# A change to a kernel

A Trainium2 kernel in raw Bass. Each change is traced through the code before it is run; then its result is given, and at the end why.

## The inputs

From the reference program:

~~~python
kernel_name = 'mk_macaron_d2_jaxref_r8_d2c130'
~~~

The reference program's inputs, by name, type and shape:

~~~text
L0_attn_x: float32 [8, 512, 128]
L0_attn_W_in: float32 [400, 128]
L0_attn_conv_w: float32 [384, 4]
L0_attn_conv_b: float32 [384]
L0_attn_A_param: float32 [16]
L0_attn_dt_bias: float32 [16]
L0_attn_W_out: float32 [128, 128]
L0_ffn_w_gate: float32 [8, 128]
L0_ffn_W1: float32 [8, 128, 512]
L0_ffn_b1: float32 [8, 512]
L0_ffn_W2: float32 [8, 512, 128]
L0_ffn_b2: float32 [8, 128]
L1_attn_W_q: float32 [128, 128]
L1_attn_W_k: float32 [128, 128]
L1_attn_W_v: float32 [128, 128]
L1_ffn_wqkv: float32 [2, 128, 1536]
L1_ffn_q_scale: float32 [2, 64]
L1_ffn_k_scale: float32 [2, 64]
L1_ffn_wo: float32 [2, 512, 128]
L1_ffn_ln_g: float32 [2, 128]
L1_ffn_ln_b: float32 [2, 128]
L1_ffn_w1: float32 [2, 128, 682]
L1_ffn_b1: float32 [2, 682]
L1_ffn_w2: float32 [2, 341, 128]
L1_ffn_b2: float32 [2, 128]
~~~

## The kernel

This version passes the check below. Parts that the changes do not touch are left out, as marked.

~~~python
import math
from contextlib import ExitStack
import numpy as np
import concourse.bass as bass
from concourse import mybir
F32 = mybir.dt.float32
F32R = mybir.dt.float32r
BF16 = mybir.dt.bfloat16
ALU = mybir.AluOpType
ACT = mybir.ActivationFunctionType
AX = mybir.AxisListType
P = 128
NB = 8
T = 512
TT = T // P
# ... lines 16 to 26 left out
MC = 3
# ... lines 28 to 31 left out
HALVES = 2
# ... lines 33 to 35 left out
HTILE = 40
NTILE = HALVES * HTILE
RING = 4
# ... lines 39 to 46 left out
SS_SCALE = 65536.0
# ... lines 48 to 52 left out
START = 1
class Phase(ExitStack):
    def __init__(self, nc):
        super().__init__()
        self.nc, self.sems, self.from_zero = nc, [], []
        self.callback(self.clear)
    def sem(self, name):
        self.sems.append(self.nc.alloc_semaphore(name=name))
        return self.sems[-1]
    def zero_sem(self, name):
        self.from_zero.append(self.nc.alloc_semaphore(name=name))
        return self.from_zero[-1]
    def block(self):
        engines = (self.nc.tensor, self.nc.scalar, self.nc.vector, self.nc.gpsimd)
        for i, s in enumerate(self.sems):
            engines[i % len(engines)].sem_inc(s, START)
        self.nc.all_engine_barrier()
        return self.enter_context(self.nc.Block())
    def clear(self):
        if self.sems or self.from_zero:
            self.nc.clear_and_free_semaphores(self.sems + self.from_zero)
            self.nc.all_engine_barrier()
# ... lines 75 to 86 left out
def store_phase(nc, m, out):
    with Phase(nc) as c:
        xout = c.enter_context(nc.sbuf_tensor("out_tokens", [P, NB * TT, P], F32))
        turned = c.sem("out_turned")
        ready = c.sem("out_ready")
        written = c.sem("out_written")
        block = c.enter_context(nc.Block())
        dst = out.rearrange("b (t p) d -> p (b t) d", p=P)
        @block.tensor
        def _(pe):
            for b in range(NB):
                if b >= 2:
                    pe.wait_ge(ready, b - 1)
                for t in range(TT):
                    col = b * T + t * P
                    tr = pe.transpose(m.ps[:, b % 2, t * P:(t + 1) * P], m.x[:, col:col + P], m.ident[:])
                tr.then_inc(turned, 1)
        @block.scalar
        def _(act):
            for b in range(NB):
                act.wait_ge(turned, b + 1)
                act.activation(xout[:, b * TT:(b + 1) * TT, :].rearrange("p t d -> p (t d)"),
                               m.ps[:, b % 2, :], ACT.Copy).then_inc(ready, 1)
        @block.sync
        def _(sp):
            for b in range(NB):
                sp.wait_ge(ready, b + 1)
                sp.dma_start(dst[:, b * TT:(b + 1) * TT, :], xout[:, b * TT:(b + 1) * TT, :]).then_inc(written, 16)
            sp.wait_ge(written, 16 * NB)
class Norm:
    def __init__(self, nc, c, m, name, cb, vb, shift=False, switch=False):
        self.m, self.cb, self.vb, self.shift, self.switch = m, cb, vb, shift, switch
        sb = lambda n: c.enter_context(nc.sbuf_tensor(f"{name}_{n}", [P, T], F32))
        self.xs, self.sq, self.rstd, self.out = sb("xs"), sb("sq"), sb("rstd"), sb("xn")
        sem = lambda n: c.sem(f"{name}_{n}")
# ... lines 122 to 128 left out
    def take(self, eng, n, src, b, after=None):
# ... lines 130 to 135 left out
    def centre(self, pe, n, src=None):
        if src is None:
            pe.wait_ge(self.taken, START + (n + 1) * (1 + self.shift))
        pe.wait_ge(self.normed, START + n)
        pe.matmul(self.m.ps[:, self.cb, :], self.m.center[:], self.xs[:] if src is None else src, start=True,
                  stop=True).then_inc(self.centred, 1)
# ... lines 142 to 145 left out
    def variance(self, pe, n):
        pe.wait_ge(self.squared, START + n + 1)
        pe.wait_ge(self.logged, START + n)
        pe.matmul(self.m.ps[:, self.vb, :], self.m.mean_of[:], self.sq[:], start=True, stop=True).then_inc(self.varied, 1)
    def scale(self, act, n):
# ... lines 151 to 154 left out
        act.activation(self.rstd[:], self.m.ps[:, self.vb, :], ACT.Ln, bias=self.m.eps[:, 0:1]).then_inc(self.logged, 1)
        act.wait_ge(self.logged, START + n + 1)
        act.activation(self.rstd[:], self.rstd[:], ACT.Exp, scale=-0.5).then_inc(self.scaled, 1)
    def norm(self, dve, n, out=None):
        dve.wait_ge(self.scaled, START + n + 1)
        dve.tensor_tensor(self.out[:] if out is None else out, self.m.ps[:, self.cb, :], self.rstd[:],
                          ALU.mult).then_inc(self.normed, 1)
def held(nc, engine, table, lo, n, top):
    return nc.values_load_multi_w_load_instructions(
        table[0:1, bass.ds(lo, n)], engines=(engine,), min_val=0, max_val=top,
# ... lines 165 to 171 stand in the diff
    GROUPS = [(0, 1), (1, NH_SEQ), (NH_SEQ, NB)]
    HALF = GROUPS.index((NH_SEQ, NB))
    AT = [sum((hi - lo) * TT * NE + NE for lo, hi in GROUPS[:i]) for i in range(len(GROUPS))]
    MOST = max(hi - lo for lo, hi in GROUPS) * TT
    group_of = [i for i, (lo, hi) in enumerate(GROUPS) for b in range(lo, hi)]
    first = app == 0
    with Phase(nc) as c:
        name = f"moe{app}"
        sb = lambda n, s, d=F32: c.enter_context(nc.sbuf_tensor(f"{name}_{n}", s, d))
        sem = lambda n: c.sem(f"{name}_{n}")
        xs = sb("xs", [P, RING, GROUP, WIDE])
        goal = sb("goal", [P, NTILE + GROUP], mybir.dt.uint32)
        xh, xl = sb("xh", [P, 2, GROUP, P], F32R), sb("xl", [P, 2, GROUP, P], F32R)
        bench = sb("bench", [P, NB * T])
        pre = bench[:, :2 * T].rearrange("p (i t) -> p i t", i=2)
# ... lines 187 to 189 left out
        x_turned, xh_done, split, up_done, biased = (sem(n) for n in ("x_turned", "xh_done", "split", "up_done", "biased"))
        y_copied, aimed = sem("y_copied"), sem("aimed")
        scattered = [c.zero_sem(f"{name}_scattered{h}") for h in range(HALVES)]
        gelued, g_turned, gh_done, gl_done, down_done, y_done = (
            sem(n) for n in ("gelued", "g_turned", "gh_done", "gl_done", "down_done", "y_done"))
        x_in = [sem(f"x_in{i}") for i in range(RING)]
# ... lines 196 to 215 left out
        tails = sb("tails", [1, HALVES, NE], mybir.dt.int32)
        turned, kept, scored, meaned, squared, logged, deviated = (
            sem(n) for n in ("turned", "kept", "scored", "meaned", "squared", "logged", "deviated"))
# ... lines 219 to 224 stand in the diff
                    for k in range(TOP)]
            raw2 = [xs[:].rearrange("q r t d -> q (r t d)")[:, :NE // 2 * T], sb("raw_w2", [P, NE // 2 * T])[:]]
            raw2 = [t.rearrange("q (e k d) -> q e k d", k=HC, d=P) for t in raw2]
# ... lines 228 to 234 left out
        block = c.block()
# ... lines 236 to 239 left out
        def source(b):
            if first:
                return tokens[:, b * TT:(b + 1) * TT, :]
            return m.ps[:, b % TURNS, :].rearrange("p (t d) -> p t d", d=P)
        @block.tensor
        def _(pe):
            def turn(b):
                if first:
                    pe.wait_ge(tok_in[b], START + 16)
                    if b >= TURNS:
                        pe.wait_ge(kept, START + b - TURNS + 1)
                elif b >= TURNS:
                    pe.wait_ge(normed, START + b - TURNS + 1)
                for t in range(TT):
                    col = b * T + t * P
                    tr = pe.transpose(m.ps[:, b % TURNS, t * P:(t + 1) * P], tokens[:, b * TT + t, :] if first else m.x[:, col:col + P],
                                      m.ident[:])
                tr.then_inc(turned, 1)
            def score(b):
# ... lines 259 to 261 left out
                if i >= len(LB):
                    pe.wait_ge(peeled, START + i - len(LB) + 1)
# ... lines 264 to 268 left out
            def ranks(i):
# ... lines 270 to 272 left out
                if i >= len(PB):
                    pe.wait_ge(indexed, START + i - len(PB) + 1)
# ... lines 275 to 281 left out
            def turn_x(i, k):
                pe.wait_ge(x_in[k % RING], START + 16 * GROUP * (i + k // RING + 1))
                pe.wait_ge(split, START + RING * i + k)
                for t in range(GROUP):
                    tr = pe.transpose(m.ps[:, XB, t * P:(t + 1) * P], xs[:, k % RING, t, :P], m.ident[:])
                tr.then_inc(x_turned, 1)
            def up(i, q, e):
                if q % GROUP == 0:
                    pe.wait_ge(split, START + RING * i + q // GROUP + 1)
                pe.wait_ge(biased, START + ROUND * i + q - 1)
# ... lines 292 to 296 left out
            def turn_g(i, q):
                pe.wait_ge(gelued, START + ROUND * i + q + 1)
                pe.wait_ge(gl_done, START + ROUND * i + q - 1)
                for k in range(HC):
                    tr = pe.transpose(m.ps[:, GB[q % 2], k * P:(k + 1) * P], g[:, q % 2, k, :], m.ident[:])
                tr.then_inc(g_turned, 1)
            def down(i, q, e):
                pe.wait_ge(gl_done, START + ROUND * i + q + 1)
# ... lines 305 to 322 left out
            if first:
                pe.wait_ge(gate_in, START + 32)
                pe.matmul(m.ps[:, CB, :NE], m.center[:], w.gate[:], start=True, stop=True).then_inc(gate_done, 1)
# ... lines 326 to 352 left out
            with pe.Fori(0, NR - 1) as b:
                round_of(b + 1)
            es = held(nc, mybir.EngineType.PE, route.owner, NTILE, GROUP, NE - 1)
            turn_g(NR - 1, ROUND - 2)
            down(NR - 1, ROUND - 3, es[GROUP - 3])
# ... lines 358 to 363 stand in the diff
                if not first:
                    return
                act.wait_ge(turned, START + b + 1)
                act.activation(m.x[:, b * T:(b + 1) * T], m.ps[:, b % TURNS, :], ACT.Copy).then_inc(kept, 1)
            def deviations(b):
                act.wait_ge(meaned, START + b + 1)
                for t in range(TT):
                    at = b * TT + t
                    sq = act.activation(squares[b % NH_SEQ][:, t, :], source(b)[:, t, :], ACT.Square, bias=nmean[:, at:at + 1],
                                        accum_out=spread[:, at:at + 1])
                sq.then_inc(squared, 1)
            def scales(i):
                at = by_tile(*GROUPS[i])
                act.wait_ge(squared, START + GROUPS[i][1])
                act.activation(spread_log[:, at], spread[:, at], ACT.Ln, bias=m.eps[:, 0:1], scale=1.0 / P).then_inc(logged, 1)
                act.wait_ge(logged, START + i + 1)
                act.activation(rstd[:, at], spread_log[:, at], ACT.Exp, scale=-0.5).then_inc(deviated, 1)
# ... lines 381 to 383 left out
            def double(b):
                act.wait_ge(normed, START + b + 1)
                act.activation(route.xt[:, 1, b, :, :P], route.xt[:, 0, b, :, :P], ACT.Copy).then_inc(doubled, 1)
            def weight_uppers():
                for i, e in enumerate(parts):
                    act.wait_ge(w1_in[i], START + 16)
                    act.activation(w.w1h[:, e, :], raw1_of(e), ACT.Copy).then_inc(hi_done, 1)
                    act.wait_ge(w2_in[i], START + 16 * PART)
                    act.activation(w.w2[:, e, :, 0, :], raw2_of(e), ACT.Copy).then_inc(hi_done, 1)
# ... lines 393 to 402 left out
            if first:
                act.wait_ge(gate_done, START + 1)
                act.activation(w.gate_c[:], m.ps[:, CB, :NE], ACT.Copy).then_inc(gate_kept, 1)
# ... lines 406 to 429 left out
            def keep_x(i, k):
                act.wait_ge(x_turned, START + RING * i + k + 1)
                act.activation(xh[:, k % 2, :, :].rearrange("p t d -> p (t d)"), m.ps[:, XB, :], ACT.Copy).then_inc(xh_done, 1)
            def gelu(i, q):
                act.wait_ge(biased, START + ROUND * i + q + 1)
                act.wait_ge(g_turned, START + ROUND * i + q - 1)
                act.activation(g[:, q % 2, :, :].rearrange("p k d -> p (k d)"), pre[:, q % 2, :], ACT.Gelu).then_inc(gelued, 1)
            def upper(i, q):
                act.wait_ge(g_turned, START + ROUND * i + q + 1)
                act.wait_ge(down_done, START + ROUND * i + q - 1)
                act.activation(gh[:, q % 2, :, :].rearrange("p k d -> p (k d)"), m.ps[:, GB[q % 2], :],
                               ACT.Copy).then_inc(gh_done, 1)
# ... lines 442 to 450 left out
            round_of(0, first=True)
            with act.Fori(0, NR - 1) as b:
# ... lines 453 to 458 stand in the diff
            def step(ins_, wait=True):
                ins_.then_inc(chain, 1)
# ... lines 461 to 463 left out
            def means(b):
# ... lines 465 to 467 left out
                else:
                    dve.wait_ge(turned, START + b + 1)
                step(dve.tensor_reduce(sums[:, at], source(b), AX.X, ALU.add))
                dve.tensor_scalar(nmean[:, at], sums[:, at], -1.0 / P, None, ALU.mult).then_inc(meaned, 1)
            def gates(i):
# ... lines 473 to 477 left out
                step(dve.tensor_tensor(z, m.ps[:, LB[i % len(LB)], lo * TT * NE:hi * TT * NE].rearrange("p (t e) -> p t e", e=NE),
# ... lines 479 to 624 left out
            def keep_x(i, k):
                dve.wait_ge(xh_done, START + RING * i + k + 1)
                dve.tensor_copy(goal[:, bass.ds(ROUND * i + GROUP * k, GROUP)], xs[:, k % RING, :, P]).then_inc(aimed, 1)
                dve.tensor_tensor(xl[:, k % 2, :, :].rearrange("p t d -> p (t d)"), m.ps[:, XB, :],
                                  xh[:, k % 2, :, :].rearrange("p t d -> p (t d)"), ALU.subtract).then_inc(split, 1)
            def bias(i, q, e):
                dve.wait_ge(up_done, START + ROUND * i + q + 1)
                dve.wait_ge(gelued, START + ROUND * i + q - 1)
                dve.tensor_tensor(pre[:, q % 2, :], m.ps[:, UB[q % 2], :], w.b1[:, bass.ds(e * T, T)], ALU.add).then_inc(biased, 1)
            def lower(i, q):
                dve.wait_ge(gh_done, START + ROUND * i + q + 1)
                dve.tensor_tensor(gl[:, q % 2, :, :].rearrange("p k d -> p (k d)"), m.ps[:, GB[q % 2], :],
                                  gh[:, q % 2, :, :].rearrange("p k d -> p (k d)"), ALU.subtract).then_inc(gl_done, 1)
# ... lines 638 to 644 left out
            def round_of(i, first=False):
                es = held(nc, mybir.EngineType.DVE, route.owner, ROUND * i, ROUND + GROUP, NE - 1)
                for q in range(ROUND):
                    if q >= 4 or not first:
                        keep_y(*((i, q - 4) if q >= 4 else (i - 1, ROUND + q - 4)), es[q])
                    bias(i, q, es[q + GROUP])
# ... lines 651 to 657 left out
            with dve.Fori(0, NR - 2) as b:
                round_of(b + 2)
            es = held(nc, mybir.EngineType.DVE, route.owner, NTILE, GROUP, NE - 1)
            keep_y(NR - 1, ROUND - 4, es[0])
            lower(NR - 1, ROUND - 2)
            keep_y(NR - 1, ROUND - 3, es[1])
# ... lines 664 to 669 stand in the diff
                pool.indirect_dma_start(
                    x_sorted[:, :], bass.IndirectOffsetOnAxis(ap=route.index[:, n, k, t:t + 1], axis=0),
                    route.xt[:, k, n, t, :], None).then_inc(scattered[n // NH_SEQ], 16)
# ... lines 673 to 678 left out
            for i, (lo, hi) in enumerate(GROUPS[:HALF]):
# ... lines 680 to 705 left out
        def _(sp):
            def load(n, at):
                if n == HTILE // GROUP:
                    sp.wait_ge(scattered[1], 16 * TOP * TT * (NB - NH_SEQ))
                    sp.wait_ge(m.tail_out[1], 16 * NE * (app + 1))
                if n >= RING:
                    sp.wait_ge(x_turned, START + n - RING + 1)
                    sp.wait_ge(aimed, START + n - RING + 1)
                for t in range(GROUP):
                    sp.dma_start(xs[:, n % RING, t, :], x_sorted[bass.ds(at[t], P), :]).then_inc(x_in[n % RING], 16)
            def rows_of(n):
                return held(nc, mybir.EngineType.SP, route.rows, GROUP * (n + 1), GROUP, ROWS - P)
            def results(h):
                for i in range(ROUND):
                    sp.wait_ge(y_out[i], 16 * len(range(i, HTILE * (h + 1), ROUND)))
                for n in range(h * NH_SEQ, (h + 1) * NH_SEQ):
                    sp.dma_start(route.yg[:, n, :, :, :].rearrange("q k t d -> q (k t) d"),
                                 y_tokens[n * TOP * T:(n + 1) * TOP * T, :].rearrange("(s p) d -> p s d", p=P)).then_inc(m.y_in[n], 16)
            LAST = NTILE // GROUP
            if first:
                sp.dma_start(m.ident[:], consts["ident"]).then_inc(ident_in, 16)
                for b in range(NB):
                    sp.dma_start(tokens[:, b * TT:(b + 1) * TT, :], x_in_hbm[b].rearrange("(t p) d -> p t d", p=P)).then_inc(tok_in[b], 16)
                for i, e in enumerate(parts):
# ... lines 730 to 748 left out
            sp.wait_ge(m.tail_out[0], 16 * NE * (app + 1))
            for n in range(LAST + RING):
                load(n, rows_of(n))
            results(0)
# ... lines 753 to 796 stand in the diff
    route.index, route.share = sb("index", [P, NB, TOP, TT], mybir.dt.uint32), sb("share", [P, NB, TOP, TT])
    route.owner, route.rows = sb("owner", [1, NTAB + GROUP], mybir.dt.int32), sb("rows", [1, NTAB + GROUP], mybir.dt.int32)
    route.pool = sb("pool", [P, PAIRS // P * WIDE])
    route.yg = route.pool[:, :PAIRS].rearrange("q (n k t d) -> q n k t d", n=NB, k=TOP, d=P)
    route.xt = route.pool[:].rearrange("q (k n t d) -> q k n t d", k=TOP, n=NB, d=WIDE)
    return route
def moe_weights(nc, c):
    w = Mem()
    sb = lambda n, s, d=F32: c.enter_context(nc.sbuf_tensor(n, s, d))
# ... lines 806 to 810 left out
def ssm_phase(nc, m, ins, route):
    with Phase(nc) as c:
        sb = lambda n, s, d=F32: c.enter_context(nc.sbuf_tensor(f"ssm_{n}", s, d))
        sem = lambda n: c.sem(f"ssm_{n}")
# ... lines 815 to 817 left out
        XB = [4, 5]
# ... lines 819 to 840 left out
        rn_ready, yb_done, out_done, x_done, y_kept = sem("rn_ready"), sem("yb_done"), sem("out_done"), sem("x_done"), sem("y_kept")
        rnormed, raw_done, cx_done, cum_done = sem("rnormed"), sem("raw_done"), sem("cx_done"), sem("cum_done")
        block = c.block()
# ... lines 844 to 848 left out
        def _(sp):
            for t, n in LOADS:
                sp.dma_start(t[:], ins[n]).then_inc(ins_in, 16)
            sp.wait_ge(zeroed, START + 1)
            sp.dma_start(w_dt[:, P - NH:P], ins["ssm_w_dt"]).then_inc(ins_in, 16)
            for t, n in LATE_LOADS:
                sp.dma_start(t[:], ins[n]).then_inc(late_in, 16)
        ALL_IN = 16 * (len(LOADS) + 1)
        @block.gpsimd
        def _(pool):
            pool.memset(w_dt[:], 0.0).then_inc(zeroed, 1)
            pool.memset(raw[:, :, 0:3], 0.0).then_inc(zeroed, 1)
        @block.tensor
        def _(pe):
# ... lines 863 to 898 left out
            for b in range(NB + 1):
# ... lines 900 to 903 left out
                if b > 0:
                    pe.wait_ge(yb_done, START + b)
                    if b > 2:
                        pe.wait_ge(x_done, START + b - 2)
                    pe.matmul(m.ps[:, 2 + b % 2, :], w_out[:], yb[:, (b - 1) % 2, :], start=True, stop=True).then_inc(out_done, 1)
        @block.scalar
        def _(act):
            def softplus(i):
                act.wait_ge(absd, START + 2 - i)
                act.activation(ez[:, i, :], az[:, i, :], ACT.Exp, scale=-1.0).then_inc(exped, 1)
                act.wait_ge(exped, START + 2 - i)
                act.activation(lz[:, i, :], ez[:, i, :], ACT.Ln, bias=1.0).then_inc(logged, 1)
            def decays(i):
                act.wait_ge(cum_done, START + 2 - i)
                act.activation(fall[:, i, :], cum[:, i, :], ACT.Exp, scale=-1.0).then_inc(curves, 1)
                act.activation(grow[:, i, :], cum[:, i, :], ACT.Exp).then_inc(curves, 1)
            act.preload_act_table_set(EXP_LN)
            for b in range(NB):
                ln.square(act, b)
                ln.scale(act, b)
                if b == 0:
                    act.wait_ge(conved, START + 3)
                    act.wait_ge(zeroed, START + 2)
                    for k in range(3):
                        act.activation(raw[:, k, 3:], m.ps[:, CONV + k, :], ACT.Copy).then_inc(raw_done, 1)
# ... lines 929 to 935 left out
        def _(dve):
# ... lines 937 to 1003 left out
            for b in range(NB + 1):
# ... lines 1005 to 1009 left out
                if b > 0:
                    dve.wait_ge(out_done, START + b)
                    xb = m.x[:, (b - 1) * T:b * T]
                    dve.tensor_tensor(xb, m.ps[:, 2 + b % 2, :], xb, ALU.add).then_inc(x_done, 1)
EXP_LN = "natural_log_exp_and_others"
GELU = "gelu_and_others"
def entry_phase(nc, m, app):
    with Phase(nc) as c:
        WAYS = 4
        lns = [Norm(nc, c, m, f"entry{app}_{i}", 2 * i, 2 * i + 1) for i in range(WAYS)]
        block = c.block()
        @block.tensor
        def _(pe):
            for b in range(NB + 2):
                if b < NB:
                    lns[b % WAYS].centre(pe, b // WAYS, m.x[:, b * T:(b + 1) * T])
                if b >= 2:
                    lns[(b - 2) % WAYS].variance(pe, (b - 2) // WAYS)
        @block.scalar
        def _(act):
            act.preload_act_table_set(EXP_LN)
            for b in range(NB + 2):
                if b < NB:
                    lns[b % WAYS].square(act, b // WAYS)
                if b >= 2:
                    lns[(b - 2) % WAYS].scale(act, (b - 2) // WAYS)
        @block.vector
        def _(dve):
            for b in range(NB):
                lns[b % WAYS].norm(dve, b // WAYS, m.u[:, b * T:(b + 1) * T])
def gated_weights(nc, c, m):
    ws = []
    sb = lambda n, s, d=F32: c.enter_context(nc.sbuf_tensor(n, s, d))
    m.both_bf, m.masks = sb("both_bf", [P, P], BF16), sb("masks_bf", [P, 2, T], BF16)
    m.tiny, m.unscale = sb("tiny", [P, 1]), sb("unscale", [P, 2])
    for l in range(2):
# ... lines 1046 to 1048 left out
        w.w1h, w.w1l = sb(f"w1_h{l}", [P, 2 * HID], F32R), sb(f"w1_l{l}", [P, 2 * HID], F32R)
        w.w2 = sb(f"w2_{l}", [P, MC, P])
        w.bias, w.b2 = sb(f"w1_bias{l}", [P, 2 * MC]), sb(f"b2_{l}", [P, 1])
# ... lines 1052 to 1068 stand in the diff
        block = c.block()
        REST = 16 * (3 + 2 * 4)
        @block.sync
        def _(sp):
            for l in range(2):
                sp.dma_start(raws[:, l, :], ins["L1_ffn_wqkv"][l]).then_inc(raw_in[l], 16)
                sp.dma_start(raw1s[:, l, :], ins["L1_ffn_w1"][l]).then_inc(raw_in[l], 16)
            for l, w in enumerate(ws):
# ... lines 1077 to 1082 stand in the diff
        def _(pool):
            def weights(l):
                w, raw, raw1 = ws[l], raws[:, l, :], raw1s[:, l, :]
                pool.wait_ge(raw_in[l], START + 32)
                pairs = [(raw, w.h[:].rearrange("p k t -> p (k t)"), w.l[:].rearrange("p k t -> p (k t)"))]
                done = split_weights(pool, pairs, steps[l], START)
                pool.wait_ge(rest_in, START + REST)
                pool.tensor_tensor(w.tables[:], w.tables[:], scales[:, l, :, :].unsqueeze(1).to_broadcast([P, TT, 4, DH]),
                                  ALU.mult).then_inc(steps[l], 1)
                pool.wait_ge(biased, START + l + 1)
                pool.tensor_scalar(raw1, raw1, lnw[:, l, 0:1], None, ALU.mult).then_inc(steps[l], 1)
                pool.wait_ge(steps[l], done + 2)
                split_weights(pool, [(raw1, w.w1h[:], w.w1l[:])], steps[l], done + 2)
            weights(1)
            pool.wait_ge(extras_in, START + 16)
# ... lines 1098 to 1119 stand in the diff
                pairs = [(raw, w.h[:].rearrange("p k t -> p (k t)"), w.l[:].rearrange("p k t -> p (k t)"))]
                done = split_weights(dve, pairs, steps[l], START)
                dve.wait_ge(rest_in, START + REST)
                dve.tensor_tensor(w.tables[:], w.tables[:], scales[:, l, :, :].unsqueeze(1).to_broadcast([P, TT, 4, DH]),
                                  ALU.mult).then_inc(steps[l], 1)
                dve.wait_ge(biased, START + l + 1)
                dve.tensor_scalar(raw1, raw1, lnw[:, l, 0:1], None, ALU.mult).then_inc(steps[l], 1)
                dve.wait_ge(steps[l], done + 2)
                split_weights(dve, [(raw1, w.w1h[:], w.w1l[:])], steps[l], done + 2)
            def bias(l):
                dve.wait_ge(biased, START + l + 1)
                dve.tensor_tensor(ws[l].bias[:], m.ps[:, WB, l * 2 * MC:(l + 1) * 2 * MC], b1[:, l, :], ALU.add)
            dve.memset(m.ps[:, WB, :4 * MC], 0.0).then_inc(cleared, 1)
            dve.memset(m.tiny[:], 2.0 ** -64)
            dve.memset(m.unscale[:, 0:1], 8 * math.log(2.0) + math.log(8.0))
            dve.memset(m.unscale[:, 1:2], 8 * math.log(2.0))
            dve.memset(m.u[:, NB * T:], 0.0)
            for k in range(2):
# ... lines 1138 to 1155 stand in the diff
                pe.wait_ge(rest_in, START + REST)
                pe.wait_ge(cleared, START + 1)
                pe.wait_ge(raw_in[l], START + 32)
                for i in range(2 * MC):
                    lo = (i // MC) * HID + (i % MC) * MW
                    n = min(MW, HID - (i % MC) * MW)
# ... lines 1162 to 1184 stand in the diff
            act.dma_start(lnw[:], ins["ln_w"]).then_inc(rest_in, 16)
            act.dma_start(b1[:], ins["b1_gated"]).then_inc(rest_in, 16)
            for w in ws:
                act.dma_start(w.tables[:], ins["rotary"]).then_inc(rest_in, 16)
            act.dma_start(raw_masks[:], ins["masks"]).then_inc(extras_in, 16)
            act.preload_act_table_set(EXP_LN)
            for n in range(1, NB + 2):
                if n <= NB:
                    lns[(n - 1) % WAYS].square(act, (n - 1) // WAYS)
                if n >= 2:
                    lns[(n - 2) % WAYS].scale(act, (n - 2) // WAYS)
def macaron_phase(nc, m, app, ws, route):
    A, K, S, O, V, F, G = 0, 1, 2, 4, 5, 6, 7
# ... lines 1198 to 1205 left out
    with Phase(nc) as c:
        name = f"mac{app}"
        sb = lambda n, s, d=F32: c.enter_context(nc.sbuf_tensor(f"{name}_{n}", s, d))
        sem = lambda n: c.sem(f"{name}_{n}")
# ... lines 1210 to 1212 left out
        turned = spare[:, :4 * T].rearrange("q (i k t) -> q i k t", i=2, k=2)
# ... lines 1214 to 1226 left out
        taken, hi_done, split = sem("taken"), sem("hi_done"), sem("split")
# ... lines 1228 to 1239 left out
        up_done, gelued, gated, down_done, f_added, x_done = (
            sem("up_done"), sem("gelued"), sem("gated"), sem("down_done"), sem("f_added"), sem("x_done"))
        block = c.block()
# ... lines 1243 to 1246 left out
        def _(pe):
            def project(k, j, t, lay, which):
# ... lines 1249 to 1259 left out
                if which == 1 and t % 2 == 0:
                    pe.wait_ge(split, START + 2 * j + t // 2 + 1)
# ... lines 1262 to 1266 left out
            def turn_qk(k, t):
# ... lines 1268 to 1272 left out
                for which, kept, done in ((1, kt_kept, k_turned), (0, qt_kept, q_turned)):
                    if not live(k + 1):
                        pe.wait_ge(kept, START + k)
                    for p in range(HP):
                        tr = pe.transpose(m.ps[:, A + which, p * P:(p + 1) * P], qkn[:, t % 2, which, p * P:(p + 1) * P], m.ident[:])
                    tr.then_inc(done, 1)
# ... lines 1279 to 1304 left out
            def turn_probs(n, r):
# ... lines 1306 to 1308 left out
                for p in range(HP):
                    tr = pe.transpose(m.ps[:, S + r, p * P:(p + 1) * P], probs[:, r, p, :], m.ident[:])
                tr.then_inc(pt_done[r], 1)
# ... lines 1312 to 1334 left out
            def centre(j):
                if not there(j):
                    return
                pe.wait_ge(f_taken, START + 2 * (j + 1))
                if there(j - 1):
                    pe.wait_ge(gated, START + MC * (j - 1) + 2)
                pe.matmul(m.ps[:, F, :], m.center[:], fs[:], start=True, stop=True).then_inc(f_centred, 1)
            def variance(j):
                if not there(j):
                    return
                pe.wait_ge(f_squared, START + j + 1)
                pe.wait_ge(gated, START + MC * j)
                pe.matmul(m.ps[:, G, :], m.mean_of[:], fq[:], start=True, stop=True).then_inc(f_varied, 1)
# ... lines 1348 to 1407 left out
        def _(act):
# ... lines 1409 to 1414 left out
            def scale(k):
# ... lines 1416 to 1419 left out
                act.activation(rn[:], ss[:], ACT.Ln, bias=m.tiny[:, 0:1], scale=SS_SCALE).then_inc(ss_logged, 1)
                act.wait_ge(ss_logged, START + k + 1)
                act.activation(rn[:], rn[:], ACT.Exp, scale=-0.5, bias=m.unscale[:, 1:2]).then_inc(rn_done, 1)
            def keep_v(k, j, t):
# ... lines 1424 to 1430 left out
                act.activation(v[:, t, :, :].rearrange("q h d -> q (h d)"), m.ps[:, V, :], ACT.Copy).then_inc(v_kept, 1)
            def keep_kt(k, t):
# ... lines 1433 to 1437 left out
                act.activation(kt[:, :, WIN + t * P:WIN + (t + 1) * P], m.ps[:, K, :].rearrange("q (p k) -> q p k", k=P),
                               ACT.Copy).then_inc(kt_kept, 1)
            def exps(k, r):
# ... lines 1441 to 1444 left out
                for p in range(HP):
                    e = act.activation(probs[:, r, p, :], m.ps[:, S + r, p * P:(p + 1) * P], ACT.Exp,
                                       bias=nmax[:, r, p:p + 1], accum_out=psum[:, r, p:p + 1])
# ... lines 1448 to 1471 left out
            def gelu(j, lay, i):
# ... lines 1473 to 1477 left out
                act.activation(gate[:width[i], i, :], m.ps[:width[i], (F, G, V)[i], :], ACT.Gelu,
                               bias=w.bias[:width[i], MC + i:MC + i + 1]).then_inc(gelued, 1)
# ... lines 1480 to 1645 left out
        def _(pool):
# ... lines 1647 to 1688 left out
            def add(k):
                if not live(k):
                    return
                pool.wait_ge(rotated, START + k + 1)
                pool.wait_ge(normed, START + k)
                pool.tensor_tensor(sums[:], turned[:, 0, :, :], turned[:, 1, :, :], ALU.add).then_inc(added, 1)
            def norm(k, t):
                if not live(k):
                    return
                pool.wait_ge(clipped, START + k + 1)
                pool.wait_ge(added, START + k + 1)
                if live(k - 2):
                    pool.wait_ge(q_turned, START + k - 1)
                    pool.wait_ge(k_turned, START + k - 1)
                pool.tensor_tensor(qkn[:, t % 2, :, :].rearrange("q k (h d) -> q k h d", d=DH),
                                   sums[:].rearrange("q k (h d) -> q k h d", d=DH),
                                   rc[:].unsqueeze(3).to_broadcast([P, 2, NHD, DH]), ALU.mult).then_inc(normed, 1)
            def share(k, r):
# ... lines 1707 to 1717 left out
            def item(i, lay=None):
                for t in range(NT):
# ... lines 1720 to 1734 left out
                    if t == 0 and there(i - 1):
                        settle(n)
                        if there(i + 1):
                            pool.wait_ge(split, START + 2 * (i + 1) + 1)
# ... lines 1739 to 1761 left out
        def _(sp):
            def even(j, t):
                k = j * NT + t
                sp.wait_ge(v_kept, START + k + 1)
                sp.wait_ge(pv_done, PV_BASE + k - NT + 1)
                if t > 0:
                    sp.dma_start(v_even[:P // 2, t, :, :], v[P // 2:, t - 1, :, :]).then_inc(v_copied[t], 16)
                sp.dma_start(v_even[P // 2:, t, :, :], v[:P // 2, t, :, :]).then_inc(v_copied[t], 16)
            sp.wait_ge(zeroed, START + 2)
            with sp.Fori(0, NI) as j:
                for t in range(NT):
                    even(j, t)
            for t in range(NT):
                sp.wait_ge(v_copied[t], START + V_MOVES[t] * NI)
def global_phase(nc, m, ins):
    with Phase(nc) as c:
        sb = lambda n, s, d=F32: c.enter_context(nc.sbuf_tensor(f"glob_{n}", s, d))
        sem = lambda n: c.sem(f"glob_{n}")
# ... lines 1780 to 1786 left out
        w_in, steps, hi_done, split, projected = sem("w_in"), sem("steps"), sem("hi_done"), sem("split"), sem("projected")
        squared, v_kept, ss_done, ss_logged, rn_done = sem("squared"), sem("v_kept"), sem("ss_done"), sem("ss_logged"), sem("rn_done")
        k_scaled, q_scaled, feated, x_done = sem("k_scaled"), sem("q_scaled"), sem("feated"), sem("x_done")
        block = c.block()
        Q, K, V, SS = 2, 3, 4, 5
        @block.sync
        def _(sp):
            sp.dma_start(raw[:], ins["qkv_global"]).then_inc(w_in, 16)
        @block.gpsimd
        def _(pool):
            ln.take(pool, 0, m.x, 0)
            ln.take(pool, 1, m.x, 1)
            with pool.Fori(0, NB) as b:
                ln.take(pool, b + 2, m.x, b + 2)
        @block.tensor
        def _(pe):
            ln.centre(pe, 0)
            ln.variance(pe, 0)
            ln.centre(pe, 1)
            with pe.Fori(0, NB) as b:
                ln.variance(pe, b + 1)
                pe.wait_ge(split, START + b + 1)
                for k in (1, 0, 2):
                    if k == Q - 2:
                        pe.wait_ge(q_scaled, START + b)
                    if k == K - 2:
                        pe.wait_ge(k_scaled, START + b)
                    if k == V - 2:
                        pe.wait_ge(v_kept, START + b)
                    mm3(pe, m.ps[:, Q + k, :], (wh[:, k, :], wl[:, k, :]), (xh[:], xl[:])).then_inc(projected, 1)
                for i in (1, 0):
                    pe.wait_ge(squared, START + 2 * b + 2 - i)
                    pe.wait_ge(ss_logged, START + 2 * b)
                    pe.matmul(m.ps[:, SS + i, :], ones[:], squares[:, i, :], start=True, stop=True).then_inc(ss_done, 1)
                ln.centre(pe, b + 2)
        @block.scalar
        def _(act):
            act.preload_act_table_set(EXP_LN)
            ln.square(act, 0)
            ln.scale(act, 0)
            ln.square(act, 1)
            with act.Fori(0, NB) as b:
                ln.scale(act, b + 1)
                for i in (1, 0):
                    act.wait_ge(projected, START + 3 * b + 2 - i)
                    act.wait_ge(ss_done, START + 2 * b)
                    act.activation(squares[:, i, :], m.ps[:, Q + i, :], ACT.Square).then_inc(squared, 1)
                act.wait_ge(projected, START + 3 * b + 3)
                act.wait_ge(feated, START + b)
                act.activation(v[:], m.ps[:, V, :], ACT.Copy).then_inc(v_kept, 1)
                for i in (1, 0):
                    act.wait_ge(ss_done, START + 2 * b + 2 - i)
                    act.wait_ge(k_scaled, START + b)
                    act.wait_ge(q_scaled, START + b)
                    act.activation(rn[:, i, :], m.ps[:, SS + i, :], ACT.Ln, bias=m.tiny[:, 0:1],
                                   scale=SS_SCALE).then_inc(ss_logged, 1)
                    act.wait_ge(ss_logged, START + 2 * b + 2 - i)
                    act.activation(rn[:, i, :], rn[:, i, :], ACT.Exp, scale=-0.5,
                                   bias=m.unscale[:, 1:2]).then_inc(rn_done, 1)
                ln.square(act, b + 2)
        @block.vector
        def _(dve):
            def halves(n):
# ... lines 1850 to 1853 left out
                dve.tensor_tensor(xl[:], ln.out[:], xh[:], ALU.subtract).then_inc(split, 1)
# ... lines 1855 to 1859 left out
            with dve.Fori(0, NB) as b:
                dve.wait_ge(split, START + b + 1)
# ... lines 1862 to 1870 left out
                dve.wait_ge(x_done, START + b)
# ... lines 1872 to 1876 left out
                dve.scalar_tensor_tensor(out=seq(m.x, b), in0=qn[:], scalar=feat[:, 0:1], in1=seq(m.x, b),
                                         op0=ALU.mult, op1=ALU.add).then_inc(x_done, 1)
IDENT = np.eye(P, dtype=np.float32)
def constants():
# ... lines 1881 to 1889 left out
    k["before"] = np.tile((e[None, :] < e[:, None]).astype(np.float32), (P, 1, 1))
# ... lines 1891 to 1915 left out
    scale = (base[None, :] ** power[:, None]).astype(f32)
    cos, sin = np.cos(freqs), np.sin(freqs)
    tab = []
    for sc, by in ((scale, f32(8.0)), (1.0 / scale, f32(1.0))):
# ... lines 1920 to 1923 left out
def build(nc, ins, out):
    with ExitStack() as c:
        m = Mem()
        sb = lambda n, s, d=F32: c.enter_context(nc.sbuf_tensor(n, s, d))
        m.x = sb("x", [P, (NB + 2) * T])
        m.ident, m.center, m.mean_of = sb("ident", [P, P]), sb("center", [P, P]), sb("mean_of", [P, P])
        m.eps, m.before = sb("eps", [P, 1]), sb("before", [P, NE, NE])
        m.ps = c.enter_context(nc.psum_tensor("banks", [P, 8, T], F32))
# ... lines 1932 to 1937 left out
        route = moe_route(nc, c)
        far = c.enter_context(Phase(nc))
        m.tail_out, m.y_in = [far.zero_sem(f"tail_out{h}") for h in range(HALVES)], [far.zero_sem(f"y_in{n}") for n in range(NB)]
# ... lines 1941 to 1953 stand in the diff
            macaron_phase(nc, m, 1, ws, route)
        store_phase(nc, m, out)
# ... lines 1956 to 1985 left out
USED = ["L0_attn_x", "L0_ffn_W1", "L0_ffn_W2", "gate_t", "b1_flat", "b2_flat", "before", "base0", "steps", "ids", "order", "low", "ident", "center",
# ... lines 1987 to 1989 left out
def kernel(**inputs):
# ... lines 1991 to 1996 left out
    ins = {n: nc.dram_tensor(f"in_{n}", a[n].shape, mybir.dt.from_np(a[n].dtype), kind="ExternalInput").ap() for n in USED}
# ... lines 1998 to 2001 left out
~~~

## The check

Each version is built for the chip and then run in the instruction-level simulator with its race detector on. The run must end, and the outputs must be finite and agree with the reference within bounds. A version can fail by a data race, a semaphore race, a deadlock, NaN or inf, wrong values, a read of memory that it has not written, or a refusal by the build. The simulator fills memory that was never written with NaN and refuses most reads of bytes that still belong to an earlier tile.

## Change 1, to the kernel above

~~~diff
--- before.py
+++ after.py
@@ -165,7 +165,7 @@
         skip_runtime_bounds_check_because="the table is made of counts that the shapes bound")[1]
 def moe_phase(nc, m, app, w, route, x_sorted, y_tokens, x_in_hbm, consts):
     XB, UB, GB, YB = 0, [1, 2], [3, 4], [5, 6]
-    TURNS, LB, PB, CB = 4, (4, 7), (5, 6), 6
+    TURNS, LB, PB, CB, BACK = 4, (4, 7), (5, 6), 6, (7, 0)
     ROUND = RING * GROUP
     NR = NTILE // ROUND
     PART = 2
@@ -219,6 +219,8 @@
         peeled, exped, selected, ranked, indexed, normed, doubled = (
             sem(n) for n in ("peeled", "exped", "selected", "ranked", "indexed", "normed", "doubled"))
         tailed, tabled, marked, chain = sem("tailed"), sem("tabled"), sem("marked"), sem("chain")
+        acc = pre.rearrange("p i (t d) -> p i t d", d=P)
+        first_done, summed, back, x_done = sem("first_done"), sem("summed"), sem("back"), sem("x_done")
         if first:
             tokens = bench[:].rearrange("p (s d) -> p s d", d=P)
             raw1 = [route.xt[:, k, NH_SEQ:, :, :].rearrange("q n t d -> q (n t d)")[:, :NE // 2 * T].rearrange("q (e t) -> q e t", t=T)
@@ -358,6 +360,14 @@
             turn_g(NR - 1, ROUND - 1)
             down(NR - 1, ROUND - 2, es[GROUP - 2])
             down(NR - 1, ROUND - 1, es[GROUP - 1])
+            pe.wait_ge(split, START + RING * NR + 1)
+            for n in range(NB):
+                pe.wait_ge(summed, START + n + 1)
+                if n >= len(BACK):
+                    pe.wait_ge(x_done, START + n - len(BACK) + 1)
+                for t in range(TT):
+                    tr = pe.transpose(m.ps[:, BACK[n % 2], t * P:(t + 1) * P], acc[:, n % 2, t, :], m.ident[:])
+                tr.then_inc(back, 1)
         @block.scalar
         def _(act):
             def keep(b):
@@ -453,6 +463,14 @@
                 round_of(b + 1)
             upper(NR - 1, ROUND - 2)
             upper(NR - 1, ROUND - 1)
+            act.wait_ge(gl_done, START + NTILE)
+            for n in range(NB):
+                act.wait_ge(m.y_in[n], 16 * (app + 1))
+                if n >= 2:
+                    act.wait_ge(back, START + n - 1)
+                for t in range(TT):
+                    fd = act.activation(acc[:, n % 2, t, :], route.yg[:, n, 0, t, :], ACT.Copy, scale=route.share[:, n, 0, t:t + 1])
+                fd.then_inc(first_done, 1)
         @block.vector
         def _(dve):
             count = [0]
@@ -664,6 +682,20 @@
             lower(NR - 1, ROUND - 1)
             keep_y(NR - 1, ROUND - 2, es[2])
             keep_y(NR - 1, ROUND - 1, es[3])
+            def add(n):
+                dve.wait_ge(back, START + n + 1)
+                xb = m.x[:, n * T:(n + 1) * T]
+                dve.tensor_tensor(xb, m.ps[:, BACK[n % 2], :], xb, ALU.add).then_inc(x_done, 1)
+            for n in range(NB):
+                dve.wait_ge(m.y_in[n], 16 * (app + 1))
+                dve.wait_ge(first_done, START + n + 1)
+                for t in range(TT):
+                    sm = dve.scalar_tensor_tensor(out=acc[:, n % 2, t, :], in0=route.yg[:, n, 1, t, :], scalar=route.share[:, n, 1, t:t + 1],
+                                                  in1=acc[:, n % 2, t, :], op0=ALU.mult, op1=ALU.add)
+                sm.then_inc(summed, 1)
+                if n >= 1:
+                    add(n - 1)
+            add(NB - 1)
         @block.gpsimd
         def _(pool):
             def send_x(n, k, t):
@@ -753,44 +785,6 @@
             results(1)
             for k in range(RING):
                 sp.wait_ge(x_in[k], START + 16 * GROUP * (NTILE // ROUND + 1))
-def combine_phase(nc, m, app, route):
-    with Phase(nc) as c:
-        name = f"moe{app}c"
-        sb = lambda n, s: c.enter_context(nc.sbuf_tensor(f"{name}_{n}", s, F32))
-        sem = lambda n: c.sem(f"{name}_{n}")
-        acc = sb("acc", [P, 2, TT, P])
-        first_done, summed, turned, x_done = sem("first_done"), sem("summed"), sem("turned"), sem("x_done")
-        block = c.block()
-        @block.vector
-        def _(dve):
-            def add(n):
-                dve.wait_ge(turned, START + n + 1)
-                xb = m.x[:, n * T:(n + 1) * T]
-                dve.tensor_tensor(xb, m.ps[:, n % 2, :], xb, ALU.add).then_inc(x_done, 1)
-            for n in range(NB):
-                dve.wait_ge(m.y_in[n], 16 * (app + 1))
-                if n >= 2:
-                    dve.wait_ge(turned, START + n - 1)
-                for t in range(TT):
-                    dve.tensor_scalar(acc[:, n % 2, t, :], route.yg[:, n, 0, t, :], route.share[:, n, 0, t:t + 1], None,
-                                      ALU.mult).then_inc(first_done, 1)
-                for t in range(TT):
-                    dve.wait_ge(first_done, START + TT * n + t + 1)
-                    dve.scalar_tensor_tensor(out=acc[:, n % 2, t, :], in0=route.yg[:, n, 1, t, :],
-                                             scalar=route.share[:, n, 1, t:t + 1], in1=acc[:, n % 2, t, :], op0=ALU.mult,
-                                             op1=ALU.add).then_inc(summed, 1)
-                if n >= 1:
-                    add(n - 1)
-            add(NB - 1)
-        @block.tensor
-        def _(pe):
-            for n in range(NB):
-                pe.wait_ge(summed, START + TT * (n + 1))
-                if n >= 2:
-                    pe.wait_ge(x_done, START + n - 1)
-                for t in range(TT):
-                    tr = pe.transpose(m.ps[:, n % 2, t * P:(t + 1) * P], acc[:, n % 2, t, :], m.ident[:])
-                tr.then_inc(turned, 1)
 def moe_route(nc, c):
     route = Mem()
     sb = lambda n, s, d=F32: c.enter_context(nc.sbuf_tensor(f"route_{n}", s, d))
@@ -1052,17 +1046,15 @@
         w.tables = sb(f"tables{l}", [P, TT, 4, DH])
         ws.append(w)
     return ws
-def last_combine_phase(nc, m, app, route, ws, ins):
+def gated_setup_phase(nc, m, ws, ins):
     WAYS, WB = 2, 7
     with Phase(nc) as c:
         sb = lambda n, s, d=F32: c.enter_context(nc.sbuf_tensor(f"last_{n}", s, d))
         sem = lambda n: c.sem(f"last_{n}")
         lns = [Norm(nc, c, m, f"last_ln{i}", 2 + 2 * i, 3 + 2 * i) for i in range(WAYS)]
-        acc = sb("acc", [P, 2, TT, P])
         raws, raw1s = sb("raw_qkv", [P, 2, 3 * T]), sb("raw_gated_w1", [P, 2, 2 * HID])
         raw_masks = sb("raw_masks", [P, 2, T])
         scales, lnw, b1 = sb("qk_scales", [P, 2, 4, DH]), sb("ln_w", [P, 2, 2]), sb("b1_raw", [P, 2, 2 * MC])
-        first_done, summed, turned, x_done = sem("first_done"), sem("summed"), sem("turned"), sem("x_done")
         raw_in = [sem(f"raw_in{l}") for l in range(2)]
         rest_in, rest2_in, extras_in = sem("rest_in"), sem("rest2_in"), sem("extras_in")
         biased, steps, cleared = sem("biased"), [sem(f"steps{l}") for l in range(2)], sem("cleared")
@@ -1077,6 +1069,7 @@
                 sp.dma_start(w.wo[:], ins["L1_ffn_wo"][l].rearrange("(j p) d -> p j d", p=P)).then_inc(rest_in, 16)
                 sp.dma_start(w.w2[:MW, 0:2, :], ins["L1_ffn_w2"][l][0:2 * MW, :].rearrange("(j p) d -> p j d", p=MW)).then_inc(rest_in, 16)
                 sp.dma_start(w.w2[:HID - 2 * MW, 2, :], ins["L1_ffn_w2"][l][2 * MW:HID, :]).then_inc(rest_in, 16)
+            for l, w in enumerate(ws):
                 sp.dma_start(w.b2[:], ins["b2_gated"][l]).then_inc(rest2_in, 16)
             sp.wait_ge(rest2_in, START + 32)
         @block.gpsimd
@@ -1098,22 +1091,6 @@
             pool.tensor_copy(m.masks[:], raw_masks[:])
         @block.vector
         def _(dve):
-            def combine(n):
-                dve.wait_ge(m.y_in[n], 16 * (app + 1))
-                if n >= 2:
-                    dve.wait_ge(turned, START + n - 1)
-                for t in range(TT):
-                    dve.tensor_scalar(acc[:, n % 2, t, :], route.yg[:, n, 0, t, :], route.share[:, n, 0, t:t + 1], None,
-                                      ALU.mult).then_inc(first_done, 1)
-                for t in range(TT):
-                    dve.wait_ge(first_done, START + TT * n + t + 1)
-                    dve.scalar_tensor_tensor(out=acc[:, n % 2, t, :], in0=route.yg[:, n, 1, t, :],
-                                             scalar=route.share[:, n, 1, t:t + 1], in1=acc[:, n % 2, t, :], op0=ALU.mult,
-                                             op1=ALU.add).then_inc(summed, 1)
-            def add(n):
-                dve.wait_ge(turned, START + n + 1)
-                xb = m.x[:, n * T:(n + 1) * T]
-                dve.tensor_tensor(xb, m.ps[:, n % 2, :], xb, ALU.add).then_inc(x_done, 1)
             def weights(l):
                 w, raw, raw1 = ws[l], raws[:, l, :], raw1s[:, l, :]
                 dve.wait_ge(raw_in[l], START + 32)
@@ -1138,18 +1115,11 @@
                 for r in range(2):
                     rows = slice(r * WIN, (r + 1) * WIN)
                     dve.tensor_copy(m.both_bf[rows, k * WIN:(k + 1) * WIN], m.ident[rows, rows])
-            for n in range(NB + 3):
-                if n < NB:
-                    combine(n)
-                if 1 <= n <= NB:
-                    add(n - 1)
-                if n >= 3:
-                    b = n - 3
-                    lns[b % WAYS].norm(dve, b // WAYS, m.u[:, b * T:(b + 1) * T])
-                if n == NB:
-                    bias(0)
-                    bias(1)
-                    weights(0)
+            for b in range(NB):
+                lns[b % WAYS].norm(dve, b // WAYS, m.u[:, b * T:(b + 1) * T])
+            bias(0)
+            bias(1)
+            weights(0)
         @block.tensor
         def _(pe):
             def bias(l):
@@ -1162,23 +1132,13 @@
                     at = l * 2 * MC + i
                     mm = pe.matmul(m.ps[:n, WB, at:at + 1], raw1s[:, l, lo:lo + n], lnw[:, l, 1:2], start=True, stop=True)
                 mm.then_inc(biased, 1)
-            for n in range(NB + 2):
+            for n in range(NB + 1):
                 if n < NB:
-                    pe.wait_ge(summed, START + TT * (n + 1))
-                    if n >= 2:
-                        pe.wait_ge(x_done, START + n - 1)
-                    for t in range(TT):
-                        tr = pe.transpose(m.ps[:, n % 2, t * P:(t + 1) * P], acc[:, n % 2, t, :], m.ident[:])
-                    tr.then_inc(turned, 1)
-                if n == 6:
-                    bias(0)
-                    bias(1)
-                if 1 <= n <= NB:
-                    b = n - 1
-                    pe.wait_ge(x_done, START + n)
-                    lns[b % WAYS].centre(pe, b // WAYS, m.x[:, b * T:(b + 1) * T])
-                if n >= 2:
-                    lns[(n - 2) % WAYS].variance(pe, (n - 2) // WAYS)
+                    lns[n % WAYS].centre(pe, n // WAYS, m.x[:, n * T:(n + 1) * T])
+                if n >= 1:
+                    lns[(n - 1) % WAYS].variance(pe, (n - 1) // WAYS)
+            bias(0)
+            bias(1)
         @block.scalar
         def _(act):
             act.dma_start(scales[:], ins["qk_scales"]).then_inc(rest_in, 16)
@@ -1941,13 +1901,12 @@
         with ExitStack() as moe:
             w = moe_weights(nc, moe)
             moe_phase(nc, m, 0, w, route, x_sorted.ap(), y_tokens.ap(), ins["L0_attn_x"], ins)
-            combine_phase(nc, m, 0, route)
             ssm_phase(nc, m, ins, route)
             moe_phase(nc, m, 1, w, route, x_sorted.ap(), y_tokens.ap(), None, ins)
         with ExitStack() as gated:
             m.u = gated.enter_context(nc.sbuf_tensor("u", [P, (NB + 2) * T], F32))
             ws = gated_weights(nc, gated, m)
-            last_combine_phase(nc, m, 1, route, ws, ins)
+            gated_setup_phase(nc, m, ws, ins)
             macaron_phase(nc, m, 0, ws, route)
             global_phase(nc, m, ins)
             entry_phase(nc, m, 1)
~~~

### Trace

1. The hunks in order.
   - `moe_phase` gains `BACK = (7, 0)`.
   - `acc` becomes a view of `pre` (the first 2T columns of `bench`), and four semaphores are added: `first_done`, `summed`, `back`, `x_done`.
   - PE gets a tail of transposes from `acc` into banks 7 and 0.
   - ACT gets a tail of scaled copies from `route.yg` into `acc`.
   - DVE gets a tail of sums and adds into `m.x`.
   - `combine_phase` goes.
   - `last_combine_phase` becomes `gated_setup_phase`, without `acc` and its semaphores.
   - SP issues the `b2` loads in a loop of their own.
   - DVE loses `combine`/`add` and runs 8 norms, then `bias(0)`, `bias(1)`, `weights(0)`.
   - PE loses its transposes and moves `bias(0)`, `bias(1)` from n == 6 to the end.
   - `build` follows the new names.

2. Does `acc` overwrite a live `pre`? The last reader is `gelu(NR-1, ROUND-1)`. ACT waits `gl_done >= START + NTILE`, 80 increments. The 80th `lower` follows `gh_done`, which follows `g_turned`, which follows the 80th `gelued`. Every `bias` write of `pre` comes before its gelu. The printed tail has no further DVE `bias`. Sizes: 2*T = 2*TT*P = 1024 fp32. The region is free.

3. Slots of `acc`. ACT n=0 and 1 run freely; n=2 waits `back >= START + 1`, the end of PE's read of slot 0; n=7 waits START + 6, the transpose of n=5, same slot. DVE n waits `first_done >= START + n + 1`, incremented by the last of four ACT instructions, and the Trainium skill's TensorE page calls ACT and DVE strict FIFO. PE waits `summed >= START + n + 1`. DVE updates each `t` in place from bytes ACT wrote, with no dependence between the four. The slots hold.

4. Bank 0 is XB. PE waits `split >= START + RING*NR + 1`, that is START + 21 with NR = 80/16 = 5. Twenty groups give 20; does a 21st exist? The PE and DVE round bodies are left out. `goal` has NTILE + GROUP columns and `keep_x` writes at `ROUND*i + GROUP*k`, so there is room for exactly one group past 80. SP loads n = 20 to 23 as well. The printed sizes agree with a 21st split, so no hang is shown. That split follows ACT's read through `xh_done`. Bank 7 was last used by LB during routing; DVE's reads there precede `summed` in its queue.

5. Banks in the tail: PE at n=2 rewrites bank 7 after `x_done >= START + 1`, the end of `add(0)`; at n=7 it needs START + 6, `add(5)`, same bank 0. DVE reads the other bank meanwhile and ACT touches only SBUF. Cycle check: DVE sums n, then `add(n-1)` waits `back` n. PE's pass n-1 needs `summed` n and, from n-1 = 2, `add(n-3)`, both already in DVE's past. No cycle.

6. Data sources: `route.yg[:, n]` is covered by `m.y_in[n] >= 16*(app+1)` on ACT and DVE alike. SP increments it in `results`, once per application. `route.share` reaches ACT through `gl_done` from DVE. `m.x` from ACT's `keep` reaches DVE through `first_done`. The ACT Copy takes a `[P, 1]` scale; the ScalarE page lets scale be a per-partition pointer. Operands are legal.

7. Setup, DMA counts: `rest_in` gets 5 from ACT (scales, lnw, b1, two tables) and 6 from SP, 11, which is REST/16 = 3 + 8. `rest2_in` gets 2, 32. The reordered `b2` loads change no count.

8. Setup, norms with WAYS = 2: PE n=0 centre(0); n=1 centre(1), variance(0); n=2 centre on lns[0] waits its `normed >= START + 1`. ACT squares 0, then 1, scales 0, and DVE norms 0. PE n=8 does variance(7). The lost `x_done` waits are covered, because `m.x` is complete before the phase. No hang.

9. Setup, bank WB = 7. PE `bias(l)` writes columns 6l to 6l+5 through six matmuls; only the last increments `biased`. DVE `bias(l)` waits `biased >= START + l + 1` and reads `m.ps[:, WB, l*2*MC:(l+1)*2*MC]`. For l = 0 that wait is met once PE's `bias(0)` finishes. PE goes straight on to `bias(1)`, writing columns 6 to 11 of the same bank on the same partitions. What keeps DVE's read of columns 0 to 5 away from those writes?

10. Before the change: PE ran both biases at n == 6, then transposed n = 6 and 7 and incremented `turned`. DVE reached `bias(0)` at n == NB after `add(7)`, which waits `turned >= START + 8`. That put `bias(1)` on PE before DVE's first read. The wait goes with the removed block.

11. After the change: DVE's last wait before `bias(0)` is in `norm` for b = 7, on `scaled`, which traces back to variance(7). On PE variance(7) is issued before either bias, so it orders neither. Then comes `biased >= START + 1`, covering `bias(0)` only. PE's `bias(1)` waits `rest_in`, `cleared` and `raw_in[1]`; none depends on DVE's read. `cleared` orders only the memset. The two accesses are unordered both ways.

12. Bytes differ, so no value is spoiled by overlap. The PSUM page, however, makes a TensorE write and a VectorE read in one bank and quadrant a collision even at disjoint columns. DVE arrives after variance(7), Ln, Exp and a multiply, while PE runs twelve small fp32 matmuls, possibly held by `raw_in[1]`; the windows can meet.

13. Other effects here: pool's rewrite of `raw1s[:, 1]` waits `biased >= START + 2`, and DVE's rewrite of `raw1s[:, 0]` waits START + 1; both follow PE's reads. DVE's `bias(1)` waits START + 2, after all bank 7 writes.

14. Weighing: the moved combine closes throughout, its shakiest point being the 21st split in unprinted lines. The fault met first is the unordered pair on bank 7, PE `bias(1)` against DVE `bias(0)`. The doubt is whether the detector reports it if the accesses miss each other in time. The forecast is a data race by PSUM bank conflict.

Verdict before the run: it fails with a data race (chance of passing: 29 in 100).

### Result

The version failed with a data race.

~~~text
PsumBankConflict: PSUM bank conflict (core 0): DVE READ(banks) and the earlier PE WRITE(banks) both use PSUM bank 7, partitions 0-31, and nothing orders them: the earlier instruction is PE instruction #2977 and engine DVE is only synchronized with PE instructions through #2971.
Prior Instruction I-12208 :  PE Matmult out=[dt.float32@banks_set+3595:[[4096, 113], [1, 1]]] in=[dt.float32@last_ln_w_set+3:[[4, 128], [1, 1]], dt.float32@last_raw_gated_w1_set+1251:[[1364, 128], [1, 113]]] start_tensor_calc=True stop_tensor_calc=True tile_size=(128, 128) tile_position=(0, 0)  update:S[last_biased]++1
Current Instruction I-12134 : DVE TensorTensor wait:S[last_biased]>=2 out=[dt.float32@w1_bias0_set:[[6, 128], [1, 6]]] in=[dt.float32@banks_set+3584:[[4096, 128], [1, 6]], dt.float32@last_b1_raw_set:[[12, 128], [1, 6]]] op=AluOpType.add 
~~~

## Trying a fix

Steps 9 to 12 found this. The earlier write is the last matmul of PE `bias(1)`, #2977; DVE `bias(0)` waits `last_biased` >= 2, START + 1, ordering PE only through #2971, six matmuls earlier. Both DVE bias reads must wait for both increments.

~~~diff
--- before.py
+++ after.py
@@ -1105,5 +1105,5 @@
                 split_weights(dve, [(raw1, w.w1h[:], w.w1l[:])], steps[l], done + 2)
             def bias(l):
-                dve.wait_ge(biased, START + l + 1)
+                dve.wait_ge(biased, START + 2)
                 dve.tensor_tensor(ws[l].bias[:], m.ps[:, WB, l * 2 * MC:(l + 1) * 2 * MC], b1[:, l, :], ALU.add)
             dve.memset(m.ps[:, WB, :4 * MC], 0.0).then_inc(cleared, 1)
~~~

START + 2 is reached when the last matmul of `bias(1)` completes, so both DVE reads of bank 7 follow every write there. PE's waits in its biases are on loads and the early memset, and none of its waits is on DVE's biases, so no cycle appears. The increment total stays two. The main risk is a later fault that this one hid, in `macaron_phase` or the left-out lines; that looks small. Chance of passing: 90 in 100.

The patched version passed the check.

The run confirms that the wait closes the pair on bank 7 and that no later fault shows; the patched version was not run on a chip. The patch cures the fault. It gives up only the overlap of DVE's `bias(0)` with PE's `bias(1)`, since DVE's `bias(1)` already waited START + 2. The forecast's hidden fault did not appear, and the change is kept whole.

## Why change 1 failed

The PSUM page decides the case: a TensorE write and a VectorE read in one bank and quadrant must be ordered, even at disjoint columns. Before the change DVE reached `bias(0)` after `add(7)`, whose `turned` wait needed the n == 7 transposes, issued by PE after both biases.

On a chip the PSUM page reports PSUM_COLLISION and mostly wrong reader data when the accesses overlap, so harm is possible; whether they meet in time was not run.

The trace in hindsight. The forecast was right, by the real cause. Step 11 decided it.

Step 10 is false in "then transposed n = 6 and 7". In the old loop the n = 6 transposes precede `if n == 6`; only those of n = 7 follow the biases. Its conclusion stands, because `add(7)` waits for the n = 7 transposes. Step 12 is false in "so no value is spoiled by overlap": the PSUM page says that a reader that collides mostly gets wrong data, at disjoint columns too.

Step 14's doubt about the detector is settled: it reported the unordered pair. Step 4's 21st `split` and last user of bank 7 rested on left-out lines, as did step 6's writer of `route.share`; the patched version's pass supports them in the simulator only.

To carry over. When a change removes or moves work between two engines, list the waits that went with it, and recheck every semaphore wait that covers only the first of several PE groups writing one PSUM bank and quadrant: disjoint columns do not make a VectorE or ScalarE access there safe.
